# Splitting the final combine on the Vector engine: linear term plus bias computed into its own SBUF tile, then added to the row sums

A Trainium2 kernel in raw Bass, reviewed for correctness before it was run.

## The reference

~~~python
import numpy as np
import jax
import jax.numpy as jnp
def _softmax(x, axis=-1):
    return jax.nn.softmax(x, axis=axis)
def _gelu(x):
    return jax.nn.gelu(x, approximate=True)
def _silu(x):
    return jax.nn.silu(x)
def _sigmoid(x):
    return jax.nn.sigmoid(x)
def _layernorm(x, axis=-1, eps=1e-05):
    m = jnp.mean(x, axis=axis, keepdims=True)
    v = jnp.var(x, axis=axis, keepdims=True)
    return (x - m) / jnp.sqrt(v + eps)
def _scatter_add(tgt, idx, src, axis=0):
    return tgt.at[idx].add(src)
def _segment_sum(src, seg, n):
    return jax.ops.segment_sum(src, seg, n)
kernel_name = 'mk_rec_standalone_d1_rec_r8_5ec8dd'
def setup_inputs(seed: int=0):
    np.random.seed(seed)
    _w = jnp.asarray
    def _rec_inputs():
        import jax
        import jax.numpy as jnp
        _rk = jax.random.key(seed)
        r_x = -0.000125008 + 0.999885 * jax.random.normal(jax.random.fold_in(_rk, 1), (512, 512), jnp.float32)
        return r_x
    r_x = _rec_inputs()
    def _L0_rec_setup():
        import jax, jax.numpy as jnp
        import numpy as np
        N_DIM = 512
        K_DIM = 256
        BATCH = 1024
        key = jax.random.key(seed)
        k_x, k_v, k_w, k_b = jax.random.split(key, 4)
        x = jax.random.normal(k_x, (BATCH, N_DIM), dtype=jnp.float32)
        V = 0.001 * jax.random.normal(k_v, (N_DIM, K_DIM), dtype=jnp.float32)
        bound = 1.0 / np.sqrt(N_DIM)
        w = jax.random.uniform(k_w, (N_DIM,), dtype=jnp.float32, minval=-bound, maxval=bound)
        b = jax.random.uniform(k_b, (1,), dtype=jnp.float32, minval=-bound, maxval=bound)
        return {'x': x, 'V': V, 'w': w, 'b': b}
    _L0_rec_all = _L0_rec_setup()
    _L0_rec_in = {k: v for k, v in _L0_rec_all.items() if k in ('V', 'w', 'b')}
    del _L0_rec_all
    return {'r_x': r_x, 'L0_rec_V': _L0_rec_in['V'], 'L0_rec_w': _L0_rec_in['w'], 'L0_rec_b': _L0_rec_in['b']}
def reference(r_x, L0_rec_V, L0_rec_w, L0_rec_b):
    import jax
    import jax.numpy as jnp
    def _L0_rec_ref(x, V, w, b):
        import jax, jax.numpy as jnp
        import numpy as np
        N_DIM = 512
        K_DIM = 256
        BATCH = 1024
        linear_outs = x @ w[:, None] + b
        v_v = V @ V.T
        xm = x @ v_v
        interaction = jnp.sum(xm * x, axis=1, keepdims=True)
        return linear_outs + interaction
    y = _L0_rec_ref(r_x, L0_rec_V, L0_rec_w, L0_rec_b)
    return y
_drawn_inputs = setup_inputs
def setup_inputs(seed=0):
    import zlib
    import numpy as np
    out = dict(_drawn_inputs(seed))
    spreads = {}
    factors = {'L0_rec_V': 2.972}
    for name, (base, spread) in spreads.items():
        noise = np.random.default_rng([zlib.crc32(name.encode()), seed]).standard_normal(out[name].shape)
        drawn = base * np.exp(spread * noise) if base else spread * noise
        out[name] = jnp.asarray(drawn.astype(out[name].dtype))
    for name, factor in factors.items():
        out[name] = (out[name] * factor).astype(out[name].dtype)
    return out
~~~

## The kernel before

This version passed the check below.

~~~python
from contextlib import ExitStack
import concourse.bass as bass
from concourse import mybir
P = 128
F32 = mybir.dt.float32
F32R = mybir.dt.float32r
BF16 = mybir.dt.bfloat16
ALU = mybir.AluOpType
ACT = mybir.ActivationFunctionType
DIRECT = (2, 1, 0, 0)
DVE_HI = (4, 4, 2, 0)
DVE_SQUARED = 1
BANK = 512
WARM_STEPS = 6
def line_layout(c, t, tiles, wide):
    chunk = c * (wide + tiles * P)
    return chunk, chunk + wide + t * P
def kernel_body(nc: bass.Bass, packed: bass.AP, out: bass.AP, chunks: int, wide: int):
    LINEAR = wide - 2
    BIAS = wide - 1
    TILES = out.shape[1]
    LINE = packed.shape[1]
    LAST = chunks - 1
    def v_at(c):
        return line_layout(c, 0, TILES, wide)[0]
    def x_at(c, t):
        return line_layout(c, t, TILES, wide)[1]
    loads = [(v_at(0), x_at(0, 1)), (x_at(0, 1), v_at(1))]
    loads += [(v_at(c), v_at(c + 1)) for c in range(1, chunks)]
    act_hi, dve_hi, los = [], [], []
    for c in range(chunks):
        v_part = (v_at(c), x_at(c, 0))
        act_hi.append(v_part)
        if DVE_HI[c] > 0:
            x_part = (x_at(c, DIRECT[c]), x_at(c, DVE_HI[c]))
            dve_hi.append(x_part)
            los.append(x_part)
        los.append(v_part)
        for t in range(DVE_HI[c], TILES, 2):
            x_part = (x_at(c, t), x_at(c, t + 2))
            act_hi.append(x_part)
            los.append(x_part)
    def count(parts, at):
        return next((i + 1 for i, (a, b) in enumerate(parts) if a <= at < b), 0)
    with ExitStack() as ctx:
        def sb(name, shape, dt=F32):
            return ctx.enter_context(nc.sbuf_tensor(name, shape, dt))
        def sem(name):
            return ctx.enter_context(nc.semaphore(name))
        line = sb("line", [P, LINE])
        hi = sb("hi", [P, LINE], F32R)
        lo = sb("lo", [P, LINE], F32R)
        squares = sb("squares", [P, TILES, LINEAR])
        copied = sb("copied", [P, LINEAR])
        sums = sb("sums", [P, TILES])
        result = sb("result", [P, TILES])
        warm_act = sb("warm_act", [P, 1])
        proj = ctx.enter_context(nc.psum_tensor("proj", [P, TILES, BANK], F32))
        ones = nc.const_aps.tensor(1.0, (P, BANK), BF16)
        warm_out = ctx.enter_context(nc.psum_tensor("warm_out", [P, BANK], F32))
        loaded = [sem(f"loaded{i}") for i in range(len(loads))]
        warm_set = sem("warm_set")
        act_hi_ready = sem("act_hi_ready")
        dve_hi_ready = sem("dve_hi_ready")
        lo_ready = sem("lo_ready")
        tile_projected = sem("tile_projected")
        act_squared = sem("act_squared")
        tile_copied = sem("tile_copied")
        dve_squared = sem("dve_squared")
        added = sem("added")
        stored = sem("stored")
        block = ctx.enter_context(nc.Block())
        def wait_hi(engine, at):
            if count(act_hi, at):
                engine.wait_ge(act_hi_ready, count(act_hi, at))
            else:
                engine.wait_ge(dve_hi_ready, count(dve_hi, at))
        @block.sync
        def _(sp):
            for i, (a, b) in enumerate(loads):
                sp.dma_start(line[:, a:b], packed[:, a:b]).then_inc(loaded[i], 16)
            sp.wait_ge(added, 1)
            sp.dma_start(out, result[:, :]).then_inc(stored, 16)
            sp.wait_ge(stored, 16)
        @block.scalar
        def _(act):
            act.wait_ge(warm_set, 1)
            nc.scalar.activation(warm_act[:, :], warm_act[:, :], ACT.Square)
            for a, b in act_hi:
                act.wait_ge(loaded[count(loads, a) - 1], 16)
                nc.scalar.copy(hi[:, a:b], line[:, a:b]).then_inc(act_hi_ready, 1)
            for t in range(TILES):
                if t == DVE_SQUARED:
                    continue
                act.wait_ge(tile_projected, t + 1)
                nc.scalar.activation(squares[:, t, :], proj[:, t, 0:LINEAR], ACT.Square,
                                     accum_out=sums[:, t:t + 1]).then_inc(act_squared, 1)
        @block.vector
        def _(dve):
            nc.vector.memset(warm_act[:, :], 1.0).then_inc(warm_set, 1)
            for a, b in los:
                if (a, b) in dve_hi:
                    dve.wait_ge(loaded[count(loads, a) - 1], 16)
                    nc.vector.tensor_copy(hi[:, a:b], line[:, a:b]).then_inc(dve_hi_ready, 1)
                wait_hi(dve, a)
                nc.vector.tensor_tensor(lo[:, a:b], line[:, a:b], hi[:, a:b].bitcast(F32),
                                        ALU.subtract).then_inc(lo_ready, 1)
            t = DVE_SQUARED
            dve.wait_ge(tile_projected, t + 1)
            nc.vector.tensor_copy(copied[:, :], proj[:, t, 0:LINEAR]).then_inc(tile_copied, 1)
            dve.wait_ge(tile_copied, 1)
            nc.vector.tensor_tensor_reduce(squares[:, t, :], proj[:, t, 0:LINEAR], copied[:, :], 1.0, 0.0,
                                           ALU.mult, ALU.add, sums[:, t:t + 1]).then_inc(dve_squared, 1)
            dve.wait_ge(act_squared, TILES - 1)
            dve.wait_ge(dve_squared, 1)
            nc.vector.scalar_tensor_tensor(out=result[:, :], in0=proj[:, :, LINEAR], scalar=line[:, BIAS:BIAS + 1],
                                           in1=sums[:, :], op0=ALU.add, op1=ALU.add).then_inc(added, 1)
        @block.tensor
        def _(pe):
            def project(c, t, x_part, v_part, first=False, last=False):
                x, v = x_at(c, t), v_at(c)
                return nc.tensor.matmul(proj[:, t, 0:wide], x_part[:, x:x + P], v_part[:, v:v + wide],
                                        start=first, stop=last)
            def wait_lo(at):
                pe.wait_ge(lo_ready, count(los, at))
            for _ in range(WARM_STEPS):
                nc.tensor.matmul(warm_out[:, :], ones[:, 0:P], ones, start=True, stop=True)
            for c in range(LAST):
                for t in range(DIRECT[c]):
                    pe.wait_ge(loaded[count(loads, x_at(c, t)) - 1], 16)
                    project(c, t, line, line, first=(c == 0))
                wait_hi(pe, v_at(c))
                for t in range(DIRECT[c], TILES):
                    if t in (DIRECT[c], DVE_HI[c]):
                        wait_hi(pe, x_at(c, t))
                    project(c, t, hi, hi, first=(c == 0))
                wait_lo(x_at(c, DIRECT[c]))
                for t in range(DIRECT[c], DVE_HI[c]):
                    project(c, t, lo, hi)
                wait_lo(v_at(c))
                for t in range(DIRECT[c], TILES):
                    project(c, t, hi, lo)
                for t in range(DVE_HI[c], TILES):
                    if t == DVE_HI[c]:
                        wait_lo(x_at(c, t))
                    project(c, t, lo, hi)
            wait_hi(pe, v_at(LAST))
            wait_hi(pe, x_at(LAST, 0))
            project(LAST, 0, hi, hi)
            project(LAST, 1, hi, hi)
            wait_lo(v_at(LAST))
            project(LAST, 0, hi, lo)
            project(LAST, 1, hi, lo)
            wait_lo(x_at(LAST, 0))
            project(LAST, 0, lo, hi, last=True).then_inc(tile_projected, 1)
            project(LAST, 1, lo, hi, last=True).then_inc(tile_projected, 1)
            wait_hi(pe, x_at(LAST, 2))
            for t in range(2, TILES):
                project(LAST, t, hi, hi)
                project(LAST, t, hi, lo)
                if t == 2:
                    wait_lo(x_at(LAST, t))
                project(LAST, t, lo, hi, last=True).then_inc(tile_projected, 1)
def kernel(r_x, L0_rec_V, L0_rec_w, L0_rec_b):
    import numpy as np
    import concourse.bacc as bacc
    from concourse.bass_utils import run_bass_kernel_spmd
    x, V, w, b = (np.ascontiguousarray(a) for a in (r_x, L0_rec_V, L0_rec_w, L0_rec_b))
    rows, n = x.shape
    tiles, chunks, wide = rows // P, n // P, V.shape[1] + 2
    xt = x.reshape(P, tiles, chunks, P).transpose(3, 2, 1, 0)
    vwb = np.concatenate([V, w[:, None], np.broadcast_to(b[None, :], (n, 1))], axis=1)
    packed = np.empty((P, line_layout(chunks, 0, tiles, wide)[0]), x.dtype)
    for c in range(chunks):
        for t in range(tiles):
            v_at, x_at = line_layout(c, t, tiles, wide)
            packed[:, x_at:x_at + P] = xt[:, c, t]
        packed[:, v_at:v_at + wide] = vwb[c * P:(c + 1) * P]
    nc = bacc.Bacc("TRN2", target_bir_lowering=False, num_devices=1)
    packed_in = nc.dram_tensor("packed", packed.shape, F32, kind="ExternalInput").ap()
    out = nc.dram_tensor("out", (P, tiles), F32, kind="ExternalOutput").ap()
    kernel_body(nc, packed_in, out, chunks, wide)
    r = run_bass_kernel_spmd(nc, [{"packed": packed}], core_ids=[0])
    return r.results[0]["out"].reshape(rows, 1)
~~~

## The change

The kernel's tail used one three-operand instruction that added the linear column in PSUM, the bias and the squared sums once all squares were done. The new version computes `linear = proj[:, :, LINEAR] + bias` as soon as all four tiles are projected, while the Scalar engine is still squaring. What remains after the last square is a four-column add of two SBUF tiles. The critical tail should therefore be shorter, with the same arithmetic order.

~~~diff
--- before.py
+++ after.py
@@ -52,8 +52,9 @@
         lo = sb("lo", [P, LINE], F32R)
         squares = sb("squares", [P, TILES, LINEAR])
         copied = sb("copied", [P, LINEAR])
         sums = sb("sums", [P, TILES])
+        linear = sb("linear", [P, TILES])
         result = sb("result", [P, TILES])
         warm_act = sb("warm_act", [P, 1])
         proj = ctx.enter_context(nc.psum_tensor("proj", [P, TILES, BANK], F32))
         ones = nc.const_aps.tensor(1.0, (P, BANK), BF16)
@@ -66,8 +67,9 @@
         tile_projected = sem("tile_projected")
         act_squared = sem("act_squared")
         tile_copied = sem("tile_copied")
         dve_squared = sem("dve_squared")
+        linear_ready = sem("linear_ready")
         added = sem("added")
         stored = sem("stored")
         block = ctx.enter_context(nc.Block())
         def wait_hi(engine, at):
@@ -110,12 +112,15 @@
             nc.vector.tensor_copy(copied[:, :], proj[:, t, 0:LINEAR]).then_inc(tile_copied, 1)
             dve.wait_ge(tile_copied, 1)
             nc.vector.tensor_tensor_reduce(squares[:, t, :], proj[:, t, 0:LINEAR], copied[:, :], 1.0, 0.0,
                                            ALU.mult, ALU.add, sums[:, t:t + 1]).then_inc(dve_squared, 1)
+            dve.wait_ge(tile_projected, TILES)
+            nc.vector.tensor_scalar(linear[:, :], proj[:, :, LINEAR], line[:, BIAS:BIAS + 1], None,
+                                    ALU.add).then_inc(linear_ready, 1)
             dve.wait_ge(act_squared, TILES - 1)
             dve.wait_ge(dve_squared, 1)
-            nc.vector.scalar_tensor_tensor(out=result[:, :], in0=proj[:, :, LINEAR], scalar=line[:, BIAS:BIAS + 1],
-                                           in1=sums[:, :], op0=ALU.add, op1=ALU.add).then_inc(added, 1)
+            dve.wait_ge(linear_ready, 1)
+            nc.vector.tensor_tensor(result[:, :], sums[:, :], linear[:, :], ALU.add).then_inc(added, 1)
         @block.tensor
         def _(pe):
             def project(c, t, x_part, v_part, first=False, last=False):
                 x, v = x_at(c, t), v_at(c)
~~~

## The check

The check is the build for the chip, then a run in the instruction-level simulator with its race detector on. The run must end, and the outputs must be finite and agree with the reference within bounds. The ways it can end:

A. it passes
B. a data race: two accesses to the same memory (SBUF, PSUM or DRAM) that nothing orders, a PSUM bank conflict among them
C. a semaphore race: a wait that different increments can meet, or an increment or clear that is not ordered with a wait and can change what the wait sees
D. deadlock or hang: instructions wait on each other for ever, whether the build finds the cycle, the simulator stops, or the run times out
E. NaN or inf turns up in an output or on the way
F. wrong values: finite, but they differ from the reference by more than the check allows
G. a read of memory that was never written or still holds another tile's data, or an access out of bounds
H. the build refuses the kernel: no space, an operand or instruction that the hardware rules do not allow, or a check of the builder such as low-precision accumulation
I. the chip stops the program with an error

## The review, before the run

Sizes: 512 rows give TILES = 4. There are 4 chunks, wide = 258, LINEAR = 256, BIAS = 257. `proj` is [128, 4, 512] fp32, so tile t owns one 2 KiB bank, and `warm_out` has a fifth.

**PSUM banks, the main risk.**
- PE writes bank t, and its last matmul per tile increments `tile_projected`. The total is 4, in order for t = 0, 1, 2, 3.
- ACT reads `proj[:, t, 0:LINEAR]` for t = 0, 2, 3 after `act.wait_ge(tile_projected, t + 1)`.
- DVE reads bank 1 only for the copy and the square, and ACT skips that tile.
- In the old code the only DVE read across all banks came after `dve.wait_ge(act_squared, TILES - 1)`. ACT and DVE therefore never shared a bank.

The new `tensor_scalar` reads `proj[:, :, LINEAR]`, one column in each of banks 0 to 3. Its only new wait is `dve.wait_ge(tile_projected, TILES)`. That orders it after PE, but not after any ACT square, because the `act_squared` wait now follows it.

ACT's square of tile 3 is released by the same value, `tile_projected >= 4`. Nothing orders the two reads of bank 3. By semaphores alone, banks 0 and 2 are unordered against ACT as well.

Rough timing from the skill's cycle formulas:
- An ACT square of 256 PSUM columns takes about (172+256)/1.2 = 357 ns.
- The DVE copy of tile 1 takes about (120+256)/0.96 = 392 ns, and the reduce should cost about the same.
- Six matmuls of 258 columns follow tile 1. At bf16 rate that is about 650 ns, so tile 3 is ready near 650 ns after tile 1.
- ACT would then square tile 3 from about 680 to 1040 ns. DVE would reach the new instruction near 785 ns, inside that window.

The columns are disjoint (0–255 against 256) and both accesses are reads, so no byte is at risk in the ordinary sense. The Trainium skill's page on PSUM says that any two engines on one bank and quadrant at once collide. It explicitly includes a ScalarE read with a VectorE read, and disjoint columns. A detector that works by bank would report this; one that ignores read pairs would not. No line in the code closes the question.

**PE against the new read.** All four final matmuls are counted by `tile_projected >= 4`, and no later matmul touches `proj`. Safe.

**SBUF.**
- `linear` is written by `tensor_scalar` and read by the final add after `dve.wait_ge(linear_ready, 1)`. Safe.
- `sums` columns 0, 2 and 3 come from ACT (`act_squared >= 3`, three increments). Column 1 comes from DVE (`dve_squared >= 1`). Both waits stand before the add. Safe.
- `result` is written once, and the store waits for `added`. Safe.
- The bias at `line[:, 257]` arrives with load 0. DVE is ordered after it through `act_hi_ready`, because ACT waited on that load before its first copy. Unchanged and safe.

**Semaphores.** `linear_ready` has one increment and one wait. `tile_projected` is incremented by PE only, and DVE waits for 2 and then 4. PE waits on nothing that DVE does after the `lo` tiles, so the earlier wait creates no cycle. No deadlock.

**Operands.** `tensor_scalar` has one PSUM tensor input and a [128, 1] fp32 pointer scalar, with `None` for the second scalar. Its output shape [128, 4] matches. The final `tensor_tensor` takes two SBUF inputs that both start at partition 0. One more 16-byte row per partition is no space problem.

**Numerics.** The order is still (linear + bias) + sums in fp32, so the result is the same as before. Every element read has been written, and column 256 is covered by each matmul.

**Least trusted place:** the `tensor_scalar` on `proj[:, :, LINEAR]`, moved ahead of the `act_squared` wait.

Chances: A 0.34, B 0.58, C 0.01, D 0.01, E 0.005, F 0.015, G 0.01, H 0.02, I 0.01.

Forecast: B

## The result

The version failed with a data race.

~~~text
PsumBankConflict: PSUM bank conflict (core 0): DVE READ(proj) and the earlier Activation READ(proj) both use PSUM bank 0, partitions 0-31, and nothing orders them: the earlier instruction is Activation instruction #9 and engine DVE is only synchronized with Activation instructions through #8. Two engines may not access one 2048-byte PSUM bank within the same 32-partition quadrant at the same time, reads included and whether or not their bytes overlap (here partitions 0-127 on Activation and 0-127 on DVE): the bank is one single-ported RAM per partition and the hardware does not arbitrate. On trn2 the NEFF runs to completion and NRT reports TRAINIUM_NC_ERROR_TYPE_PSUM_COLLISION (NRT_EXEC_COMPLETED_WITH_ERR, code 1004), a colliding read can return corrupted data and a colliding Activation or DVE write is mostly dropped; measured for every pairing of a PE write, an Activation read or write and a DVE read or write in one block, clean across quadrants and across banks. Order the two with a semaphore wait, or put them on different banks. (neuron-cc's scheduler fences such pairs, in a pass concourse does not run; Tile serializes the accesses to each PSUM bank.)
Prior Instruction I-79 : ACT Activation wait:S[tile_projected]>=1 out=[dt.float32@squares_set:[[1024, 128], [1, 256]], dt.float32@sums_set:[[4, 128], [1, 1]]] in=[dt.float32@proj_set:[[2048, 128], [1, 256]], 0, 1, 0] func=ActivationFunctionType.Square  update:S[act_squared]++1
Current Instruction I-118 : DVE TensorScalarPtr wait:S[tile_projected]>=4 out=[dt.float32@linear_set:[[4, 128], [1, 4]]] in=[dt.float32@proj_set+256:[[2048, 128], [512, 4]], dt.float32@line_set+257:[[3080, 128], [1, 1]]] op0=AluOpType.add reverse0=False op1=AluOpType.bypass reverse1=False apply_transpose=False is_tensor_scalar_addr=False is_scalar_tensor_tensor=False is_tensor_tensor_scan=False negate_second_output=False  update:S[linear_ready]++1
~~~

## Why

The fault is the position of the new instruction relative to the `act_squared` wait. The change issues `nc.vector.tensor_scalar(linear[:, :], proj[:, :, LINEAR], ...)` after `dve.wait_ge(tile_projected, TILES)` and before `dve.wait_ge(act_squared, TILES - 1)`. The first wait orders the read after PE. It says nothing about the Scalar engine's squares, which read three of the same banks.

**Which banks are shared.** `proj` is `[P, TILES, BANK]` in fp32 with BANK = 512, so each tile fills one 2048-byte bank. The message shows the DVE operand as `proj_set+256:[[2048, 128], [512, 4]]`, which is column 256 of banks 0, 1, 2 and 3. ACT reads columns 0 to 255 of banks 0, 2 and 3, and skips tile 1 because of `if t == DVE_SQUARED`. The bytes are disjoint, but three banks are common on all 128 partitions.

**Why the tool names #9 and #8.**
- The lists give `act_hi` 1 part for chunk 0, 1 for chunk 1, 2 for chunk 2 and 3 for chunk 3, so 7 copies.
- With the warm-up activation in front, the last copy is Activation instruction 8. The first square, for t = 0, is instruction 9.
- That agrees with the message, whose earlier instruction waits for `S[tile_projected]>=1` and reads `proj_set` from offset 0, which is bank 0.
- The last entry of `los` makes DVE wait for `act_hi_ready` at 7, so DVE is known to follow Activation instruction 8.
- No wait between there and the `tensor_scalar` carries any later ACT progress. `tile_projected` comes from PE, and PE learns nothing from the squares. `tile_copied` is DVE's own.

The square of tile 0 is therefore unordered with the new read, and the message names bank 0. By the same reasoning the squares of tiles 2 and 3 are unordered in banks 2 and 3. The message prints only one pair.

**Why the version before passed.** Its only DVE read across all banks was the `scalar_tensor_tensor`, placed after `dve.wait_ge(act_squared, TILES - 1)`. That wait is for 3, and ACT makes exactly three increments, one per square. The read followed all ACT work in PSUM. It also followed PE, because the last square waits for `tile_projected` at 4.

**Repair (none is shown; not run).** The smallest one moves `dve.wait_ge(act_squared, TILES - 1)` above the `tensor_scalar`. All three squares are then complete before DVE touches their banks, so the conflict is cured and not merely hidden. The new `tile_projected` wait becomes redundant but harmless.

The cost is that the early start is lost. The tail then holds two DVE instructions where it held one, so returning to the `scalar_tensor_tensor` is probably the better choice. Waiting only for `act_squared` at 2 would not do: it orders the squares of tiles 0 and 2 and leaves bank 3 open. One way to keep the overlap would be to put the linear column in banks that ACT does not read (not run).

`linear_ready`, `dve_squared`, the `linear` tile and the final `tensor_tensor` have no part in the fault.

The run does not settle whether anything else would fail once this is ordered, nor how the two reads fall in time.

## On a chip

It can do harm: the Trainium skill's page on PSUM reports that ScalarE and VectorE reads overlapping in time on one bank and quadrant, disjoint columns included, end the run with status 1004 and mostly return wrong data. The tool message names the same status and says that a colliding read can return corrupted data. Whether the reads of this kernel overlap in time on a chip is not shown; bank 3 is the likeliest place, since one value of `tile_projected` releases both its square and the new read.

## The review in hindsight

The review found the fault and forecast B. The deciding step was to ask what the new wait orders: "That orders it after PE, but not after any ACT square, because the `act_squared` wait now follows it." It also noted that disjoint columns and two reads do not excuse a shared bank.

There are two small flaws. The timing section uses "bf16 rate" for operands declared `F32R`, which nothing printed supports. The tool judged by ordering and named bank 0, which the review also lists as unordered against ACT.

The sentence that ACT and DVE "never shared a bank" in the old code is too strong. They shared banks 0, 2 and 3, with the `act_squared` wait between the accesses.

The 0.34 left for A rested on the possibility that the detector ignores read pairs, which the review could not close from the code.

## What to carry to other kernels

When an instruction that reads PSUM is moved ahead of a wait, list every engine that the wait ordered it against, not only the producer of its data. Two engines reading one 2048-byte bank on the same 32 partitions need an order between them even when their columns are disjoint. A strided read that takes one column per tile touches every tile's bank, so it must be ordered against the other engines' work in each of those banks.
